# A change to a kernel

A Trainium2 kernel in raw Bass for eight cores. Each change is traced through the code before it is run; then its result is given, and at the end why.

## The inputs

From the reference program:

~~~python
kernel_name = 'mk_seq_postln_d1_jaxref_4096_8fc910'
def setup_inputs(seed: int = 0):
    np.random.seed(seed)
    _w = jnp.asarray
    def _L0_attn_setup():
        import jax, jax.numpy as jnp
        import numpy as np
        import math
        D_MODEL = 2048
        D_STATE = 16
        EXPAND = 2
        D_INNER = D_MODEL * EXPAND
        DT_RANK = math.ceil(D_MODEL / 16)
        BATCH, SEQ_LEN = (2, 512)
        key = jax.random.key(seed)
        ks = jax.random.split(key, 6)
        x = jax.random.normal(ks[0], (BATCH, SEQ_LEN, D_INNER), dtype=jnp.float32)
        A_log = jnp.log(jax.random.uniform(ks[1], (D_INNER, D_STATE), minval=0.5, maxval=16.0, dtype=jnp.float32))
        D = jnp.ones((D_INNER,), dtype=jnp.float32)
        x_proj_w = 0.02 * jax.random.normal(ks[2], (DT_RANK + 2 * D_STATE, D_INNER), dtype=jnp.float32)
        dt_init_std = DT_RANK ** (-0.5)
        dt_proj_w = jax.random.uniform(ks[3], (D_INNER, DT_RANK), minval=-dt_init_std, maxval=dt_init_std, dtype=jnp.float32)
        dt = jnp.exp(jax.random.uniform(ks[4], (D_INNER,), dtype=jnp.float32) * (math.log(0.1) - math.log(0.001)) + math.log(0.001))
        dt = jnp.clip(dt, 0.0001, None)
        dt_proj_b = dt + jnp.log(-jnp.expm1(-dt))
        return {'x': x, 'A_log': A_log, 'D': D, 'x_proj_w': x_proj_w, 'dt_proj_w': dt_proj_w, 'dt_proj_b': dt_proj_b}
    _L0_attn_in = _L0_attn_setup()
    def _L0_ffn_setup():
        import jax, jax.numpy as jnp
        import numpy as np
        QMAX = 127.0
        key = jax.random.key(seed)
        k1, k2 = jax.random.split(key)
        input_act = jax.random.normal(k1, (4, 2048, 4096), dtype=jnp.float32)
        weight = jax.random.normal(k2, (4096, 4096), dtype=jnp.float32) * 0.02
        return {'input_act': input_act, 'weight': weight}
    _L0_ffn_in = _L0_ffn_setup()
    _d = {
        "L0_attn_x": _L0_attn_in["x"],
        "L0_attn_A_log": _L0_attn_in["A_log"],
        "L0_attn_D": _L0_attn_in["D"],
        "L0_attn_x_proj_w": _L0_attn_in["x_proj_w"],
        "L0_attn_dt_proj_w": _L0_attn_in["dt_proj_w"],
        "L0_attn_dt_proj_b": _L0_attn_in["dt_proj_b"],
        "L0_ffn_weight": _L0_ffn_in["weight"],
    }
    _x0 = _d["L0_attn_x"]
    _d["L0_attn_x"] = jax.random.normal(jax.random.fold_in(jax.random.key(seed), 1), (4, 2048, 4096), dtype=_x0.dtype)
    del _x0
    return _d
~~~

## The kernel

This version passes the check below. Parts that the changes do not touch are left out, as marked.

~~~python
from contextlib import ExitStack
import numpy as np
import concourse.bass as bass
import concourse.mybir as mybir
from concourse.bass_utils import run_bass_kernel_spmd
F32 = mybir.dt.float32
BF16 = mybir.dt.bfloat16
F16 = mybir.dt.float16
AF = mybir.ActivationFunctionType
OP = mybir.AluOpType
AX = mybir.AxisListType
MAGIC = 1536.0
EPS = 1e-5
def _build(D, P, L, N, R):
    assert D == 4096 and P == 1024 and L == 1024 and N == 16 and R == 128
    T = P + L
    NT = D // 128
    G = NT * N
    NC8 = L // 128
    XP = R + 2 * N
    NB = D // 128
    NJ = D // 512
    nc = bass.Bass("TRN2", target_bir_lowering=False)
    def dram_in(name, shape, dt=F32):
        return nc.dram_tensor(name, shape, dt, kind="ExternalInput").ap()
    xT = dram_in("xT", [D, T])
    x_own = dram_in("x_own", [L, D])
    alog_in = dram_in("alog", [128, NT * N])
    dvec_in = dram_in("dvec", [128, NT])
    dtb_in = dram_in("dtb", [128, NT])
    xpw_in = dram_in("xpw", [128, NT * XP])
    dtw_in = dram_in("dtw", [R, D])
    W_in = dram_in("W", [D, D])
    identb_in = dram_in("identb", [128, 128], BF16)
# ... lines 35 to 41 stand in the diff
    es = ExitStack()
    with es:
        def sem(name):
# ... lines 45 to 51 stand in the diff
        l_ye = sem("l_ye")
        l_dst = [sem(f"l_dst{k}") for k in range(2)]
        l_W = [sem(f"l_W{k}") for k in range(2)]
        l_dch = [sem(f"l_dch{k}") for k in range(4)]
        l_rst = [sem(f"l_rst{k}") for k in range(4)]
# ... lines 57 to 81 stand in the diff
            return stack.enter_context(nc.psum_tensor(name, [128, cols], dt))
        identb = sb(es, "identb_sb", 128, BF16)
        identh = sb(es, "identh_sb", 128, F16)
        identf = sb(es, "identf_sb", 128)
        eps_sb = sb(es, "eps_sb", 1)
# ... lines 87 to 102 left out
        dtin = sb(esAD, "dtin", T, BF16)
        dtw16 = sb(esAD, "dtw16", D, BF16)
        A_sb = sb(esAD, "A_sb", G)
        dtb = sb(esAD, "dtb_sb", NT)
        dvec = sb(esAD, "dvec_sb", NT)
        esX = ExitStack()
        alog = sb(esX, "alog_sb", G)
        xwf = sb(esX, "xwf", NT * XP)
        xw16 = sb(esX, "xw16", NT * XP, BF16)
        dwf = sb(esX, "dwf", D)
        xld = [sb(esX, f"xld{k}", T) for k in range(4)]
        xb = [sb(esX, f"xb{k}", T, BF16) for k in range(4)]
        ps_dtin = pst(esX, "ps_dtin", T)
        ps_bc = pst(esX, "ps_bc", T)
# ... lines 117 to 147 stand in the diff
        xqT = sb(esF, "xqT", NT * L, BF16)
        slab = [sb(esF, f"slab{k}", NT * 512, BF16) for k in range(2)]
        Wn = [sb(esF, f"Wn{k}", D) for k in range(2)]
        ye = sb(esF, "ye", D, BF16)
        qb = [sb(esF, f"qb{k}", D, F16) for k in range(2)]
# ... lines 153 to 155 left out
        sqj = [sb(esF, f"sqj{k}", 512, BF16) for k in range(2)]
        ps_T = [pst(esF, f"ps_T{k}", 1024, F16) for k in range(2)]
        ps_F = [pst(esF, f"ps_F{k}", 512) for k in range(5)]
        ps_W = pst(esF, "ps_W", 512)
        esF.close()
# ... lines 161 to 174 stand in the diff
            return 2 * b + 1 if b < 4 else b + 8
        def kE(tt, grp):
            return 4 * sE(tt) + grp
        def kW(b, grp):
            return 4 * sW(b) + grp
        blk = es.enter_context(nc.Block())
        @blk.sync
        def _(sp):
# ... lines 183 to 185 left out
            sp.dma_start(out=dvec[:], in_=dvec_in[:]).then_inc(l_small, 16)
            sp.dma_start(out=identb[:], in_=identb_in[:]).then_inc(l_small, 16)
            sp.dma_start(out=identh[:], in_=identh_in[:]).then_inc(l_small, 16)
            sp.dma_start(out=identf[:], in_=identf_in[:]).then_inc(l_small, 16)
            for i in range(NT):
                k = i % 4
                if i >= 4:
                    if i % 2 == 0:
                        sp.wait_ge(v_xc, (i - 4) // 2 + 1)
                    else:
                        sp.wait_ge(a_xc, (i - 4) // 2 + 1)
# ... lines 197 to 234 stand in the diff
                    sp.wait_ge(a_q, tt - 1)
                sp.dma_start(out=xe[tt % 2], in_=x_own[tt * 128 : (tt + 1) * 128, :]).then_inc(l_xe[tt % 2], 16)
            def load_y(tt):
                if tt >= 1:
                    sp.wait_ge(v_z, tt)
                sp.dma_start(out=ye[:], in_=yT_hbm[tt * 128 : (tt + 1) * 128, :]).then_inc(l_ye, 16)
            def load_r(tt):
# ... lines 242 to 249 left out
                sp.dma_start(out=rl[tt % 4][:, 0 : D - 512],
                             in_=r_hbm[tt * 128 : (tt + 1) * 128, 0 : D - 512]).then_inc(l_rl[tt % 4], 16)
            load_x(0)
            sp.wait_ge(l_yst[0], 16 * (NT // 2))
            sp.wait_ge(l_yst[1], 16 * (NT // 2))
# ... lines 255 to 268 left out
        def _(pe):
            pe.wait_ge(v_xw, 1)
            for i in range(NT):
# ... lines 272 to 275 left out
                for c in range(T // 512):
                    pe.matmul(ps_dtin[:, c * 512 : (c + 1) * 512], xw16[:, i * XP : i * XP + R],
                              xb[i % 4][:, c * 512 : (c + 1) * 512], start=(i == 0), stop=(i == NT - 1))
                for c in range(T // 512):
                    mm = pe.matmul(ps_bc[0 : 2 * N, c * 512 : (c + 1) * 512],
                                   xw16[:, i * XP + R : (i + 1) * XP],
# ... lines 282 to 289 stand in the diff
                if i == 0 and c == 0:
                    pe.wait_ge(v_dtin, 1)
                    pe.wait_ge(a_dtin, 1)
                    pe.wait_ge(g_dw, 1)
                if 4 * i + c > 0:
# ... lines 295 to 348 stand in the diff
                if n == 0:
# ... lines 350 to 389 stand in the diff
                        pe.wait_ge(v_ev, k // 2)
                    else:
                        pe.wait_ge(a_ev, k // 2)
            def transpose_q(tt, grp):
# ... lines 394 to 397 left out
                for c in range(8):
                    o = (grp * 8 + c) * 128
                    mm = pe.matmul(ps_T[k % 2][:, c * 128 : (c + 1) * 128], qb[sE(tt) % 2][:, o : o + 128], identh[:],
                                   is_transpose=True, start=True, stop=True)
                mm.then_inc(p_T, 1)
            def transpose_W(b, grp):
# ... lines 404 to 407 left out
                for c in range(8):
                    o = (grp * 8 + c) * 128
                    mm = pe.matmul(ps_T[k % 2][:, c * 128 : (c + 1) * 128], qb[sW(b) % 2][:, o : o + 128], identh[:],
                                   is_transpose=True, start=True, stop=True)
                mm.then_inc(p_T, 1)
            def ffn(jg, tt):
# ... lines 414 to 423 left out
                for kt in range(NT):
                    mm = pe.matmul(ps_F[q % 5][:], xqT[:, kt * L + tt * 128 : kt * L + (tt + 1) * 128],
                                   slab[jg % 2][:, kt * 512 : (kt + 1) * 512], start=(kt == 0), stop=(kt == NT - 1))
                mm.then_inc(p_F, 1)
            def spread_scale(jg):
# ... lines 429 to 431 left out
                for c in range(4):
                    b = 4 * jg + c
                    mm = pe.matmul(ps_W[:, c * 128 : (c + 1) * 128], wsc[:, b : b + 1].to_broadcast([128, 128]),
                                   identf[:], is_transpose=True, start=True, stop=True)
                mm.then_inc(p_w, 1)
# ... lines 437 to 462 left out
        def _(act):
# ... lines 464 to 466 left out
            act.activation(alog[:], alog[:], AF.Exp).then_inc(a_A, 1)
            for i in range(1, NT, 2):
# ... lines 469 to 471 left out
                act.activation(xb[i % 4][:], xld[i % 4][:], AF.Copy).then_inc(a_xc, 1)
            act.wait_ge(p_xproj, NT)
            act.activation(dtin[:, 0:1024], ps_dtin[:, 0:1024], AF.Copy).then_inc(a_dtin, 1)
            def exp_dt(i, c):
                act.wait_ge(p_dtp, 4 * i + c + 1)
                if c % 2 == 0 and 2 * i + c // 2 > 0:
                    act.wait_ge(a_ln, 2 * i + c // 2)
                act.activation(ebuf[:, (c % 2) * 512 : (c % 2 + 1) * 512], ps_dt[:], AF.Exp,
                               bias=dtb[:, i : i + 1]).then_inc(a_exp, 1)
# ... lines 481 to 568 stand in the diff
                    act.wait_ge(p_T, 4 * (sE(tt) - 1))
                act.activation(qb[sE(tt) % 2][:].bitcast(BF16), xe[tt % 2], AF.Square,
                               accum_out=dssq[:, tt : tt + 1]).then_inc(a_ssq, 1)
                act.wait_ge(a_ssq, tt + 1)
                act.activation(dlnv[:, tt : tt + 1], dssq[:, tt : tt + 1], AF.Ln, scale=1.0 / D,
                               bias=eps_sb[:]).then_inc(a_rs, 1)
                act.wait_ge(a_rs, 2 * tt + 1)
                act.activation(drstd[:, tt : tt + 1], dlnv[:, tt : tt + 1], AF.Exp, scale=-0.5).then_inc(a_rs, 1)
            def quant_x(tt):
                act.wait_ge(v_qs, tt + 1)
                act.activation(qb[sE(tt) % 2][:], xe[tt % 2], AF.Copy, scale=dqs[:, tt : tt + 1],
                               bias=MAGIC).then_inc(a_q, 1)
            def quant_W(b):
# ... lines 582 to 584 left out
                act.activation(qb[sW(b) % 2][:], Wn[b % 2][:], AF.Copy, scale=wqs[:, b : b + 1],
                               bias=MAGIC).then_inc(a_wq, 1)
# ... lines 587 to 590 left out
            def evac_q(tt, grp):
                k = kE(tt, grp)
                act.wait_ge(p_T, k + 1)
                dst = bass.AP(xqT, grp * 8 * L + tt * 128, [[NT * L, 128], [L, 8], [1, 128]])
                act.activation(dst, ps_T[k % 2][:].rearrange("p (a b) -> p a b", b=128), AF.Copy,
                               bias=-MAGIC).then_inc(a_ev, 1)
            def evac_W(b, grp):
# ... lines 598 to 602 left out
                dst = bass.AP(slab[(b // 4) % 2], grp * 8 * 512 + (b % 4) * 128, [[NT * 512, 128], [512, 8], [1, 128]])
                act.activation(dst, ps_T[k % 2][:].rearrange("p (a b) -> p a b", b=128), AF.Copy,
                               bias=-MAGIC).then_inc(a_ev, 1)
            def scale_rows(jg):
# ... lines 607 to 609 left out
                act.activation(wscR[jg % 2][:], ps_W[:], AF.Copy).then_inc(a_wr, 1)
            def square_r(q):
                jg, tt = divmod(q, NC8)
# ... lines 613 to 615 left out
                src = rl[tt % 4][:, D - 512 : D] if jg == NJ - 1 else dch[q % 4][:]
                act.activation(sqj[q % 2][:], src, AF.Square, accum_out=rssq[:, q : q + 1]).then_inc(a_sq, 1)
            def final_scale(tt):
                f = tt * 8
                act.wait_ge(v_var, tt + 1)
                act.activation(fst[:, f + 4 : f + 5], fst[:, f + 3 : f + 4], AF.Ln, bias=eps_sb[:]).then_inc(a_fr, 1)
                act.wait_ge(a_fr, 2 * tt + 1)
                act.activation(fst[:, f + 5 : f + 6], fst[:, f + 4 : f + 5], AF.Exp, scale=-0.5).then_inc(a_fr, 1)
# ... lines 624 to 626 left out
            act.wait_ge(g_eps, 1)
# ... lines 628 to 670 left out
        def _(v):
            tiny = [0]
            def step(ins):
                ins.then_inc(v_tiny, 1)
# ... lines 675 to 679 left out
            v.tensor_scalar_mul(A_sb[:], alog[:], -1.0).then_inc(v_A, 1)
# ... lines 681 to 684 left out
                v.tensor_copy(xb[i % 4][:], xld[i % 4][:]).then_inc(v_xc, 1)
            v.wait_ge(p_xproj, NT)
            v.wait_ge(g_dw, 1)
            v.wait_ge(a_A, 1)
# ... lines 689 to 736 stand in the diff
                nc.vector.scalar_tensor_tensor(xe[tt % 2], xe[tt % 2], 1.0, ye[:], OP.mult, OP.add,
                                               accum_out=zsum[:, tt : tt + 1]).then_inc(v_z, 1)
                v.wait_ge(v_z, tt + 1)
                v.tensor_scalar_mul(nmean[:, tt : tt + 1], zsum[:, tt : tt + 1], -1.0 / D).then_inc(v_nm, 1)
            def absmax_d(tt):
                v.wait_ge(g_d, tt + 1)
# ... lines 743 to 747 left out
            def act_scale(tt):
                v.wait_ge(a_rs, 2 * tt + 2)
                nc.vector.scalar_tensor_tensor(asc[:, tt : tt + 1], damax[:, tt : tt + 1], 1.0 / 127.0,
                                               drstd[:, tt : tt + 1], OP.mult, OP.mult).then_inc(v_asc, 1)
# ... lines 752 to 759 left out
            def evac_q(tt, grp):
                k = kE(tt, grp)
                v.wait_ge(p_T, k + 1)
                dst = bass.AP(xqT, grp * 8 * L + tt * 128, [[NT * L, 128], [L, 8], [1, 128]])
                v.tensor_scalar_add(dst, ps_T[k % 2][:].rearrange("p (a b) -> p a b", b=128),
                                    -MAGIC).then_inc(v_ev, 1)
            def evac_W(b, grp):
# ... lines 767 to 771 left out
                dst = bass.AP(slab[(b // 4) % 2], grp * 8 * 512 + (b % 4) * 128, [[NT * 512, 128], [512, 8], [1, 128]])
                v.tensor_scalar_add(dst, ps_T[k % 2][:].rearrange("p (a b) -> p a b", b=128),
                                    -MAGIC).then_inc(v_ev, 1)
            def ffn_out(q):
                jg, tt = divmod(q, NC8)
# ... lines 777 to 781 left out
                nc.vector.scalar_tensor_tensor(o16[q % 2][:], ps_F[q % 5][:], asc[:, tt : tt + 1], wscR[jg % 2][:],
                                               OP.mult, OP.mult).then_inc(v_fo, 1)
                v.wait_ge(l_dch[q % 4], 16 * (q // 4 + 1))
                v.wait_ge(v_fo, q + 1)
                dst = dch[q % 4][:]
                if jg == NJ - 1:
                    dst = rl[tt % 4][:, D - 512 : D]
# ... lines 789 to 794 left out
                nc.vector.scalar_tensor_tensor(dst, dch[q % 4][:], drstd[:, tt : tt + 1], o16[q % 2][:],
                                               OP.mult, OP.add, accum_out=rsum[:, q : q + 1]).then_inc(v_r, 1)
            def final_stats(tt):
# ... lines 798 to 800 left out
                step(v.reduce_sum(fst[:, f : f + 1], bass.AP(rsum, tt, [[NC8 * NJ, 128], [NC8, NJ]]), axis=AX.X))
                step(v.tensor_scalar_mul(fst[:, f : f + 1], fst[:, f : f + 1], 1.0 / D))
                step(v.reduce_sum(fst[:, f + 1 : f + 2], bass.AP(rssq, tt, [[NC8 * NJ, 128], [NC8, NJ]]), axis=AX.X))
                step(v.tensor_tensor(fst[:, f + 2 : f + 3], fst[:, f : f + 1], fst[:, f : f + 1], OP.mult))
                nc.vector.scalar_tensor_tensor(fst[:, f + 3 : f + 4], fst[:, f + 1 : f + 2], 1.0 / D,
                                               fst[:, f + 2 : f + 3], OP.mult, OP.subtract).then_inc(v_var, 1)
            def final_norm(tt):
# ... lines 808 to 810 left out
                v.tensor_scalar(rl[tt % 4], rl[tt % 4], fst[:, f : f + 1], fst[:, f + 5 : f + 6],
                                OP.subtract, OP.mult).then_inc(v_n, 1)
# ... lines 813 to 858 left out
            final_norm(NC8 - 2)
            final_norm(NC8 - 1)
        @blk.gpsimd
        def _(g_):
# ... lines 863 to 904 stand in the diff
                g_.wait_ge(g_d, tt + 1)
                g_.dma_start(out=d_hbm[tt * 128 : (tt + 1) * 128, :], in_=xe[tt % 2]).then_inc(l_dst[tt % 2], 16)
            def load_dch(q):
                jg, tt = divmod(q, NC8)
                if q - 4 >= NC8 * (NJ - 1):
                    g_.wait_ge(v_r, q - 3)
                elif q >= 4:
                    g_.wait_ge(l_rst[q % 4], 16 * (q // 4))
                    g_.wait_ge(a_sq, q - 3)
                g_.wait_ge(l_dst[tt % 2], 16 * (tt // 2 + 1))
                g_.dma_start(out=dch[q % 4][:],
                             in_=bass.AP(d_hbm.tensor, tt * 128 * D + jg * 512, [[D, 128], [1, 512]])
                             ).then_inc(l_dch[q % 4], 16)
            def store_r(q):
                jg, tt = divmod(q, NC8)
                g_.wait_ge(v_r, q + 1)
                g_.dma_start(out=bass.AP(r_hbm.tensor, tt * 128 * D + jg * 512, [[D, 128], [1, 512]]),
# ... lines 922 to 938 left out
def kernel(L0_attn_x, L0_attn_A_log, L0_attn_D, L0_attn_x_proj_w,
# ... lines 940 to 944 left out
    N = A_log.shape[1]
    R = np.asarray(L0_attn_dt_proj_w).shape[1]
    P = Tfull // 2
    L = Tfull // 2
    NT = Dm // 128
    key = (Dm, P, L, N, R)
    if key not in _NC_CACHE:
        _NC_CACHE[key] = _build(Dm, P, L, N, R)
# ... lines 953 to 957 left out
    dvec = by_tile(L0_attn_D)
    dtb = by_tile(L0_attn_dt_proj_b)
    xpw = by_tile(np.asarray(L0_attn_x_proj_w, np.float32).T)
    dtw = np.ascontiguousarray(np.asarray(L0_attn_dt_proj_w, np.float32).T)
    Wm = np.ascontiguousarray(np.asarray(L0_ffn_weight, np.float32))
    identb = np.eye(128, dtype=np.float32).astype(ml_dtypes.bfloat16)
    identh = np.eye(128, dtype=np.float16)
    identf = np.eye(128, dtype=np.float32)
    in_maps = []
    for c in range(8):
        b, h = c // 2, c % 2
        xT = np.zeros((Dm, P + L), np.float32)
        if h == 1:
            xT[:, 0:P] = x[b, 0:P].T
        xT[:, P:] = x[b, h * L : (h + 1) * L].T
        in_maps.append({
            "xT": xT, "x_own": np.ascontiguousarray(x[b, h * L : (h + 1) * L]),
            "alog": alog, "dvec": dvec, "dtb": dtb, "xpw": xpw, "dtw": dtw, "W": Wm,
            "identb": identb, "identh": identh, "identf": identf,
# ... lines 977 to 979 left out
    for c in range(8):
        b, h = c // 2, c % 2
        out[b, h * L : (h + 1) * L] = res.results[c]["out"]
    return out
~~~

## The check

Each version is built for the chip and then run in the instruction-level simulator with its race detector on. The run must end, and the outputs must be finite and agree with the reference within bounds. A version can fail by a data race, a semaphore race, a deadlock, NaN or inf, wrong values, a read of memory that it has not written, or a refusal by the build. The simulator fills memory that was never written with NaN and refuses most reads of bytes that still belong to an earlier tile.

## Change 1, to the kernel above

~~~diff
--- before.py
+++ after.py
@@ -35,7 +35,6 @@
     identh_in = dram_in("identh", [128, 128], F16)
     identf_in = dram_in("identf", [128, 128])
     out_hbm = nc.dram_tensor("out", [L, D], F32, kind="ExternalOutput").ap()
-    c_hbm = nc.dram_tensor("c_st", [N, L], BF16).ap()
     yT_hbm = nc.dram_tensor("yT_st", [L, D], BF16).ap()
     d_hbm = nc.dram_tensor("d_st", [L, D], F32).ap()
     r_hbm = nc.dram_tensor("r_st", [L, D], F32).ap()
@@ -45,7 +44,9 @@
             return es.enter_context(nc.semaphore(name))
         l_small, l_xw, l_dw = sem("l_small"), sem("l_xw"), sem("l_dw")
         l_x = [sem(f"l_x{k}") for k in range(4)]
-        l_cst, l_C = sem("l_cst"), sem("l_C")
+        l_w = [sem(f"l_w{k}") for k in range(5)]
+        l_h = [sem(f"l_h{k}") for k in range(6)]
+        l_u = sem("l_u")
         l_xt = [sem(f"l_xt{k}") for k in range(2)]
         l_yst = [sem(f"l_yst{k}") for k in range(2)]
         l_xe = [sem(f"l_xe{k}") for k in range(2)]
@@ -57,25 +58,24 @@
         l_rl = [sem(f"l_rl{k}") for k in range(4)]
         l_out = [sem(f"l_out{k}") for k in range(4)]
         p_xproj, p_bt = sem("p_xproj"), sem("p_bt")
-        p_dtp, p_tr = sem("p_dtp"), sem("p_tr")
-        p_P, p_O, p_ns = sem("p_P"), sem("p_O"), sem("p_ns")
+        p_dtp, p_c, p_O, p_y = sem("p_dtp"), sem("p_c"), sem("p_O"), sem("p_y")
         p_T, p_F, p_w = sem("p_T"), sem("p_F"), sem("p_w")
         v_xw, v_xc, v_A, v_bc, v_dtin = sem("v_xw"), sem("v_xc"), sem("v_A"), sem("v_bc"), sem("v_dtin")
-        v_BT, v_dg = sem("v_BT"), sem("v_dg")
-        v_R, v_P, v_O = sem("v_R"), sem("v_P"), sem("v_O")
+        v_BT, v_dg, v_dD = sem("v_BT"), sem("v_dg"), sem("v_dD")
+        v_R, v_c, v_O = sem("v_R"), sem("v_c"), sem("v_O")
         v_z, v_nm, v_am, v_qs = sem("v_z"), sem("v_nm"), sem("v_am"), sem("v_qs")
         v_wam, v_wqs, v_ev = sem("v_wam"), sem("v_wqs"), sem("v_ev")
         v_tiny = sem("v_tiny")
         v_asc, v_fo, v_r = sem("v_asc"), sem("v_fo"), sem("v_r")
         v_var, v_n = sem("v_var"), sem("v_n")
         a_A, a_xc, a_dtin = sem("a_A"), sem("a_xc"), sem("a_dtin")
-        a_exp, a_ln, a_dd = sem("a_exp"), sem("a_ln"), sem("a_dd")
-        a_E, a_dA, a_y, a_tr = sem("a_E"), sem("a_dA"), sem("a_y"), sem("a_tr")
+        a_exp, a_ln = sem("a_exp"), sem("a_ln")
+        a_E, a_dA, a_y = sem("a_E"), sem("a_dA"), sem("a_y")
         a_ssq, a_rs, a_q = sem("a_ssq"), sem("a_rs"), sem("a_q")
         a_wr = sem("a_wr")
         a_wq, a_ev, a_sq, a_fr = sem("a_wq"), sem("a_ev"), sem("a_sq"), sem("a_fr")
-        g_dw, g_u, g_x, g_c = sem("g_dw"), sem("g_u"), sem("g_x"), sem("g_c")
-        g_dg, g_d, g_eps = sem("g_dg"), sem("g_d"), sem("g_eps")
+        g_dw, g_up, g_uo, g_x, g_w = sem("g_dw"), sem("g_up"), sem("g_uo"), sem("g_x"), sem("g_w")
+        g_d, g_eps = sem("g_d"), sem("g_eps")
         def sb(stack, name, cols, dt=F32, parts=128):
             return stack.enter_context(nc.sbuf_tensor(name, [parts, cols], dt))
         def pst(stack, name, cols, dt=F32):
@@ -117,31 +117,31 @@
         esX.close()
         esD = ExitStack()
         bcS = sb(esD, "bcS", T, BF16, 32)
-        BT = sb(esD, "BT", 2 * NC8 * 32)
-        diagP = sb(esD, "diagP", N * NC8 * 128, BF16)
-        diagO = sb(esD, "diagO", N * NC8 * 128, BF16)
-        Crep = sb(esD, "Crep", N * L, BF16)
+        BT = sb(esD, "BT", 2 * NC8 * 32, BF16)
+        diagB = sb(esD, "diagB", N * NC8 * 128, BF16)
+        diagC = sb(esD, "diagC", N * NC8 * 128, BF16)
         ones = sb(esD, "ones", P, BF16)
         xt = [sb(esD, f"xt{k}", T) for k in range(2)]
         ebuf = sb(esD, "ebuf", 1024)
-        dts = [sb(esD, f"dts{k}", T) for k in range(2)]
+        dts = [sb(esD, f"dts{k}", T) for k in range(3)]
         tot = [sb(esD, f"tot{k}", 1) for k in range(2)]
-        ubuf = sb(esD, "ubuf", T, BF16)
-        uT = [sb(esD, f"uT{k}", T, BF16) for k in range(2)]
+        up = [sb(esD, f"up{k}", P, BF16) for k in range(2)]
+        uo = sb(esD, "uo", L, BF16)
+        uT = [sb(esD, f"uT{k}", L, BF16) for k in range(2)]
         x16 = [sb(esD, f"x16{k}", L, BF16) for k in range(2)]
         dD = [sb(esD, f"dD{k}", 128, BF16) for k in range(2)]
         Er = [sb(esD, f"Er{k}", P, BF16) for k in range(3)]
+        wr = [sb(esD, f"wr{k}", P, BF16) for k in range(5)]
+        wT = [sb(esD, f"wT{k}", P, BF16) for k in range(5)]
         dAr = [sb(esD, f"dAr{k}", L, BF16) for k in range(3)]
-        hr = [sb(esD, f"hr{k}", L, BF16) for k in range(3)]
-        gr = [sb(esD, f"gr{k}", L, BF16) for k in range(3)]
+        hr = [sb(esD, f"hr{k}", L, BF16) for k in range(6)]
+        hT = [sb(esD, f"hT{k}", L, BF16) for k in range(6)]
         carry = sb(esD, "carry", 2 * N)
-        y16 = sb(esD, "y16", L, BF16)
         yT16 = [sb(esD, f"yT16{k}", L, BF16) for k in range(2)]
-        ps_P = pst(esD, "ps_P", P)
-        ps_O = pst(esD, "ps_O", L)
+        ps_O = [pst(esD, f"ps_O{k}", L) for k in range(2)]
         ps_y = pst(esD, "ps_y", L)
         ps_dt = pst(esD, "ps_dt", 512)
-        ps_tr = pst(esD, "ps_tr", 1024, BF16)
+        ps_c = pst(esD, "ps_c", 512)
         esD.close()
         esAD.close()
         esF = ExitStack()
@@ -161,14 +161,10 @@
         xe = [slab[1][:, k * 2 * D : (k + 1) * 2 * D].bitcast(F32) for k in range(2)]
         rl = [Wn[k][:] for k in range(2)]
         rl += [slab[0][:, k * 2 * D : (k + 1) * 2 * D].bitcast(F32) for k in range(2)]
-        tr_at = {("u", 0, 0): 0, ("u", 0, 1): 1}
-        for i in range(NT):
-            if i >= 1:
-                tr_at[("y", i - 1)] = len(tr_at)
-            if i + 1 < NT:
-                tr_at[("u", i + 1, 0)] = len(tr_at)
-                tr_at[("u", i + 1, 1)] = len(tr_at)
-        tr_at[("y", NT - 1)] = len(tr_at)
+        PL = N + 5
+        y_at = {}
+        for k in range(G):
+            y_at.setdefault(k - k % N + max(k % N + 3, 5 + (k % N) // 2), []).append(k)
         def sE(tt):
             return 2 * tt if tt < 4 else tt + 4
         def sW(b):
@@ -197,38 +193,53 @@
                 sp.dma_start(out=xld[k][:], in_=xT[i * 128 : (i + 1) * 128, :]).then_inc(l_x[k], 16)
                 if i == 3:
                     sp.dma_start(out=dwf[:], in_=dtw_in[:]).then_inc(l_dw, 16)
-            sp.wait_ge(v_bc, 1)
-            sp.dma_start(out=c_hbm[:], in_=bcS[N : 2 * N, P:T]).then_inc(l_cst, 16)
             sp.wait_ge(p_xproj, NT)
             sp.wait_ge(g_dw, 1)
             for i in range(2):
                 sp.dma_start(out=xt[i][:], in_=xT[i * 128 : (i + 1) * 128, :]).then_inc(l_xt[i], 16)
-            sp.wait_ge(l_cst, 16)
-            for q in range(4):
+            def by_piece(t):
+                return t[:].rearrange("p (c d) -> p c d", d=128)
+            def turn_u(i):
+                sp.wait_ge(g_uo, i + 1)
+                if i >= 2:
+                    sp.wait_ge(p_O, N * (i - 1))
+                sp.dma_start(out=by_piece(uT[i % 2]), in_=uo[:], transpose=True).then_inc(l_u, 16)
+            def turn_w(p):
+                sp.wait_ge(g_w, p + 1)
+                if p >= 5:
+                    sp.wait_ge(p_c, p - 4)
+                sp.dma_start(out=by_piece(wT[p % 5]), in_=wr[p % 5][:], transpose=True).then_inc(l_w[p % 5], 16)
+            def turn_h(g):
+                sp.wait_ge(v_O, g + 1)
+                if g >= 6:
+                    sp.wait_ge(p_y, g - 5)
+                sp.dma_start(out=by_piece(hT[g % 6]), in_=hr[g % 6][:], transpose=True).then_inc(l_h[g % 6], 16)
+            def store_y(i):
+                sp.wait_ge(a_y, i + 1)
                 sp.dma_start(
-                    out=Crep[:, q * 4 * L : (q + 1) * 4 * L],
-                    in_=bass.AP(c_hbm.tensor, q * 4 * L, [[0, 128], [1, 4 * L]]),
-                ).then_inc(l_C, 16)
-            for i in range(NT):
-                if i + 2 < NT:
-                    sp.wait_ge(g_x, i + 1)
-                    sp.dma_start(out=xt[i % 2][:],
-                                 in_=xT[(i + 2) * 128 : (i + 3) * 128, :]).then_inc(l_xt[i % 2], 16)
-                if i >= 1:
-                    sp.wait_ge(a_tr, tr_at[("y", i - 1)] + 1)
-                    sp.dma_start(
-                        out=bass.AP(yT_hbm.tensor, (i - 1) * 128, [[D, 128], [128 * D, NC8], [1, 128]]),
-                        in_=yT16[(i - 1) % 2][:],
-                    ).then_inc(l_yst[(i - 1) % 2], 16)
-            i = NT - 1
-            sp.wait_ge(a_tr, tr_at[("y", i)] + 1)
-            sp.dma_start(
-                out=bass.AP(yT_hbm.tensor, i * 128, [[D, 128], [128 * D, NC8], [1, 128]]),
-                in_=yT16[i % 2][:],
-            ).then_inc(l_yst[i % 2], 16)
-            sp.wait_ge(v_O, G)
-            sp.wait_ge(g_c, G)
-            sp.wait_ge(p_ns, G)
+                    out=bass.AP(yT_hbm.tensor, i * 128, [[D, 128], [128 * D, NC8], [1, 128]]),
+                    in_=yT16[i % 2][:],
+                ).then_inc(l_yst[i % 2], 16)
+            turn_u(0)
+            for p in range(PL):
+                turn_w(p)
+            sp.wait_ge(g_x, 1)
+            sp.dma_start(out=xt[0][:], in_=xT[2 * 128 : 3 * 128, :]).then_inc(l_xt[0], 16)
+            for g in range(G):
+                i, n = divmod(g, N)
+                if g + PL < G:
+                    turn_w(g + PL)
+                turn_h(g)
+                if n == 6 and i >= 1:
+                    store_y(i - 1)
+                if n == 8 and i + 1 < NT:
+                    turn_u(i + 1)
+                if n == 9 and i + 3 < NT:
+                    sp.wait_ge(g_x, i + 2)
+                    sp.dma_start(out=xt[(i + 3) % 2][:],
+                                 in_=xT[(i + 3) * 128 : (i + 4) * 128, :]).then_inc(l_xt[(i + 3) % 2], 16)
+            store_y(NT - 1)
+            sp.wait_ge(a_y, NT)
             def load_x(tt):
                 if tt >= 2:
                     sp.wait_ge(l_dst[tt % 2], 16 * (tt // 2))
@@ -282,8 +293,9 @@
                                    xb[i % 4][:, c * 512 : (c + 1) * 512], start=(i == 0), stop=(i == NT - 1))
                 mm.then_inc(p_xproj, 1)
             pe.wait_ge(v_bc, 1)
+            ps_bt = ps_c[:].bitcast(BF16)
             for c in range(2 * NC8):
-                mm = pe.matmul(ps_tr[:, c * 32 : (c + 1) * 32], bcS[:, c * 128 : (c + 1) * 128],
+                mm = pe.matmul(ps_bt[:, c * 32 : (c + 1) * 32], bcS[:, c * 128 : (c + 1) * 128],
                                identb[0:32, 0:32], is_transpose=True, start=True, stop=True)
             mm.then_inc(p_bt, 1)
             def dt_proj(i, c):
@@ -295,54 +307,30 @@
                     pe.wait_ge(a_exp, 4 * i + c)
                 pe.matmul(ps_dt[:], dtw16[:, i * 128 : (i + 1) * 128], dtin[:, c * 512 : (c + 1) * 512],
                           start=True, stop=True).then_inc(p_dtp, 1)
-            def transpose_u(i, half):
-                at = tr_at[("u", i, half)]
-                if at == 0:
+            def last_state(p):
+                i, n = divmod(p, N)
+                if p == 0:
                     pe.wait_ge(v_BT, 1)
-                else:
-                    pe.wait_ge(a_tr, at)
-                pe.wait_ge(g_u, 2 * i + half + 1)
+                if n == 0 and i >= 2:
+                    pe.wait_ge(v_c, i - 1)
+                pe.wait_ge(l_w[p % 5], 16 * (p // 5 + 1))
+                o = (i % 2) * N + n
                 for c in range(NC8):
-                    mm = pe.matmul(ps_tr[:, c * 128 : (c + 1) * 128],
-                                   ubuf[:, half * P + c * 128 : half * P + (c + 1) * 128], identb[:],
-                                   is_transpose=True, start=True, stop=True)
-                mm.then_inc(p_tr, 1)
-            def transpose_y(i):
-                pe.wait_ge(a_tr, tr_at[("y", i)])
-                pe.wait_ge(a_y, i + 1)
-                for c in range(NC8):
-                    mm = pe.matmul(ps_tr[:, c * 128 : (c + 1) * 128], y16[:, c * 128 : (c + 1) * 128],
-                                   identb[:], is_transpose=True, start=True, stop=True)
-                mm.then_inc(p_tr, 1)
-            def dbx_prefix(g):
+                    mm = pe.matmul(ps_c[:, o : o + 1], wT[p % 5][:, c * 128 : (c + 1) * 128],
+                                   BT[:, c * 32 + n : c * 32 + n + 1], start=(c == 0), stop=(c == NC8 - 1))
+                mm.then_inc(p_c, 1)
+            def scan_input(g):
                 i, n = divmod(g, N)
                 if n == 0:
-                    pe.wait_ge(a_tr, tr_at[("u", i, 0)] + 1)
+                    pe.wait_ge(l_u, 16 * (i + 1))
                 if i == 0:
-                    pe.wait_ge(v_dg, n + 1)
-                if g >= 1:
-                    pe.wait_ge(v_P, g)
+                    pe.wait_ge(v_dg, 2 * n + 1)
+                if g >= 2:
+                    pe.wait_ge(v_O, g - 1)
                 for c in range(NC8):
                     o = (n * NC8 + c) * 128
-                    mm = pe.matmul(ps_P[:, c * 128 : (c + 1) * 128], uT[i % 2][:, c * 128 : (c + 1) * 128],
-                                   diagP[:, o : o + 128], start=True, stop=True)
-                mm.then_inc(p_P, 1)
-            def dbx_own(g):
-                i, n = divmod(g, N)
-                if n == 0:
-                    pe.wait_ge(a_tr, tr_at[("u", i, 1)] + 1)
-                if i == 0:
-                    if n < 8:
-                        pe.wait_ge(v_dg, N + n + 1)
-                    else:
-                        pe.wait_ge(g_dg, n - 7)
-                if g >= 1:
-                    pe.wait_ge(v_O, g)
-                for c in range(NC8):
-                    o = (n * NC8 + c) * 128
-                    mm = pe.matmul(ps_O[:, c * 128 : (c + 1) * 128],
-                                   uT[i % 2][:, P + c * 128 : P + (c + 1) * 128],
-                                   diagO[:, o : o + 128], start=True, stop=True)
+                    mm = pe.matmul(ps_O[g % 2][:, c * 128 : (c + 1) * 128], uT[i % 2][:, c * 128 : (c + 1) * 128],
+                                   diagB[:, o : o + 128], start=True, stop=True)
                 mm.then_inc(p_O, 1)
             def sum_states(g):
                 i, n = divmod(g, N)
@@ -350,40 +338,36 @@
                     if i >= 1:
                         pe.wait_ge(a_y, i)
                     pe.wait_ge(g_x, i + 1)
-                    pe.wait_ge(a_dd, i + 1)
-                    for c in range(L // 512):
-                        pe.matmul(ps_y[:, c * 512 : (c + 1) * 512], dD[i % 2][:],
-                                  x16[i % 2][:, c * 512 : (c + 1) * 512], start=True, stop=False)
-                pe.wait_ge(g_c, g + 1)
-                for c in range(L // 512):
-                    mm = pe.matmul(ps_y[:, c * 512 : (c + 1) * 512], identb[:],
-                                   gr[g % 3][:, c * 512 : (c + 1) * 512], start=False, stop=(n == N - 1))
-                mm.then_inc(p_ns, 1)
+                    pe.wait_ge(v_dD, i + 1)
+                    for c in range(NC8):
+                        pe.matmul(ps_y[:, c * 128 : (c + 1) * 128], x16[i % 2][:, c * 128 : (c + 1) * 128],
+                                  dD[i % 2][:], start=(c % 4 == 0), stop=False)
+                if i == 0:
+                    pe.wait_ge(v_dg, 2 * n + 2)
+                pe.wait_ge(l_h[g % 6], 16 * (g // 6 + 1))
+                for c in range(NC8):
+                    o = (n * NC8 + c) * 128
+                    mm = pe.matmul(ps_y[:, c * 128 : (c + 1) * 128], diagC[:, o : o + 128],
+                                   hT[g % 6][:, c * 128 : (c + 1) * 128], start=False, stop=(n == N - 1))
+                mm.then_inc(p_y, 1)
             for c in range(4):
                 dt_proj(0, c)
-            transpose_u(0, 0)
-            transpose_u(0, 1)
-            dbx_prefix(0)
-            for g in range(G):
+            for c in range(4):
+                dt_proj(1, c)
+            for p in range(PL - 3):
+                last_state(p)
+            scan_input(0)
+            for g in range(G + 3):
                 i, n = divmod(g, N)
                 if g + 1 < G:
-                    dbx_prefix(g + 1)
-                dbx_own(g)
-                if g >= 2:
-                    sum_states(g - 2)
-                if i + 1 < NT:
-                    if n in (1, 3, 5, 7):
-                        dt_proj(i + 1, n // 2)
-                    if n == 9:
-                        transpose_u(i + 1, 0)
-                    if n == 12:
-                        transpose_u(i + 1, 1)
-                if n == 6 and i >= 1:
-                    transpose_y(i - 1)
-            sum_states(G - 2)
-            sum_states(G - 1)
-            transpose_y(NT - 1)
-            pe.wait_ge(a_tr, len(tr_at))
+                    scan_input(g + 1)
+                if g + PL - 3 < G:
+                    last_state(g + PL - 3)
+                for k in y_at.get(g, []):
+                    sum_states(k)
+                if i + 2 < NT and n in (0, 1, 4, 5):
+                    dt_proj(i + 2, (0, 1, 4, 5).index(n))
+            pe.wait_ge(a_y, NT)
             def free_T(k):
                 if k >= 2:
                     if k % 2 == 0:
@@ -481,88 +465,72 @@
             def ln_dt(i, half):
                 act.wait_ge(a_exp, 4 * i + 2 * half + 2)
                 if half == 0:
-                    act.activation(dts[i % 2][:, 0:P], ebuf[:], AF.Ln, bias=1.0,
+                    if i >= 2:
+                        act.wait_ge(v_R, i - 1)
+                    if i >= 3:
+                        act.wait_ge(a_E, N * (i - 2))
+                    act.activation(dts[i % 3][:, 0:P], ebuf[:], AF.Ln, bias=1.0,
                                    accum_out=tot[i % 2][:]).then_inc(a_ln, 1)
                 else:
-                    act.activation(dts[i % 2][:, P:T], ebuf[:], AF.Ln, bias=1.0).then_inc(a_ln, 1)
-            def diag_D(i):
-                if i >= 2:
-                    act.wait_ge(p_ns, N * (i - 2) + 1)
-                act.activation(dD[i % 2][:], identb[:], AF.Copy, scale=dvec[:, i : i + 1]).then_inc(a_dd, 1)
-            def evac_u(i, half):
-                act.wait_ge(p_tr, tr_at[("u", i, half)] + 1)
-                if i >= 2:
-                    if half == 0:
-                        act.wait_ge(p_P, N * (i - 1))
-                    else:
-                        act.wait_ge(p_O, N * (i - 1))
-                act.activation(uT[i % 2][:, half * P : (half + 1) * P], ps_tr[:], AF.Copy).then_inc(a_tr, 1)
-            def evac_y(i):
-                act.wait_ge(p_ns, N * (i + 1))
-                if i >= 1:
-                    act.wait_ge(p_tr, tr_at[("y", i - 1)] + 1)
-                act.activation(y16[:], ps_y[:], AF.Copy).then_inc(a_y, 1)
-            def evac_yT(i):
-                act.wait_ge(p_tr, tr_at[("y", i)] + 1)
-                if i >= 2:
-                    act.wait_ge(l_yst[i % 2], 16 * (i // 2))
-                act.activation(yT16[i % 2][:], ps_tr[:], AF.Copy).then_inc(a_tr, 1)
-            def decay_prefix(g):
-                i, n = divmod(g, N)
+                    if i >= 3:
+                        act.wait_ge(a_dA, N * (i - 2))
+                        act.wait_ge(g_uo, i - 2)
+                    act.activation(dts[i % 3][:, P:T], ebuf[:], AF.Ln, bias=1.0).then_inc(a_ln, 1)
+            def prepare(i):
+                exp_dt(i, 0)
+                exp_dt(i, 1)
+                ln_dt(i, 0)
+                exp_dt(i, 2)
+                exp_dt(i, 3)
+                ln_dt(i, 1)
+            def decay_prefix(p):
+                i, n = divmod(p, N)
                 if n == 0:
                     act.wait_ge(v_R, i + 1)
-                if g >= 3:
-                    act.wait_ge(v_P, g - 2)
-                act.activation(Er[g % 3][:], dts[i % 2][:, 0:P], AF.Exp,
-                               scale=A_sb[:, g : g + 1]).then_inc(a_E, 1)
+                if p >= 3:
+                    act.wait_ge(g_w, p - 2)
+                act.activation(Er[p % 3][:], dts[i % 3][:, 0:P], AF.Exp,
+                               scale=A_sb[:, p : p + 1]).then_inc(a_E, 1)
             def decay_own(g):
                 i, n = divmod(g, N)
                 if n == 0:
                     act.wait_ge(a_ln, 2 * i + 2)
                 if g >= 3:
                     act.wait_ge(v_O, g - 2)
-                act.activation(dAr[g % 3][:], dts[i % 2][:, P:T], AF.Exp,
+                act.activation(dAr[g % 3][:], dts[i % 3][:, P:T], AF.Exp,
                                scale=A_sb[:, g : g + 1]).then_inc(a_dA, 1)
+            def evac_y(i):
+                act.wait_ge(p_y, N * (i + 1))
+                if i >= 2:
+                    act.wait_ge(l_yst[i % 2], 16 * (i // 2))
+                act.activation(yT16[i % 2][:], ps_y[:], AF.Copy).then_inc(a_y, 1)
             act.wait_ge(v_dtin, 1)
             act.wait_ge(g_dw, 1)
             act.wait_ge(v_A, 1)
-            exp_dt(0, 0)
-            exp_dt(0, 1)
-            ln_dt(0, 0)
-            exp_dt(0, 2)
-            exp_dt(0, 3)
-            ln_dt(0, 1)
-            diag_D(0)
-            evac_u(0, 0)
-            evac_u(0, 1)
-            decay_prefix(0)
-            decay_prefix(1)
+            prepare(0)
+            for p in range(5):
+                decay_prefix(p)
+            prepare(1)
+            for p in range(5, PL):
+                decay_prefix(p)
             decay_own(0)
+            decay_own(1)
             for g in range(G):
                 i, n = divmod(g, N)
                 if g + 2 < G:
-                    decay_prefix(g + 2)
-                if g + 1 < G:
-                    decay_own(g + 1)
-                if i >= 1 and n == 2:
+                    decay_own(g + 2)
+                if g + PL < G:
+                    decay_prefix(g + PL)
+                if i >= 1 and n == 4:
                     evac_y(i - 1)
-                if i >= 1 and n == 7:
-                    evac_yT(i - 1)
-                if i + 1 < NT:
-                    if n in (2, 4, 6, 8):
-                        exp_dt(i + 1, n // 2 - 1)
-                    if n == 4:
-                        ln_dt(i + 1, 0)
-                    if n == 8:
-                        ln_dt(i + 1, 1)
-                    if n == 10:
-                        evac_u(i + 1, 0)
-                    if n == 11:
-                        diag_D(i + 1)
-                    if n == 13:
-                        evac_u(i + 1, 1)
+                if i + 2 < NT:
+                    if n in (1, 2, 5, 6):
+                        exp_dt(i + 2, (1, 2, 5, 6).index(n))
+                    if n == 3:
+                        ln_dt(i + 2, 0)
+                    if n == 7:
+                        ln_dt(i + 2, 1)
             evac_y(NT - 1)
-            evac_yT(NT - 1)
             def row_scale(tt):
                 act.wait_ge(g_d, tt + 1)
                 if sE(tt) >= 2:
@@ -689,48 +657,58 @@
             v.tensor_copy(bcS[:], ps_bc[0:32, :]).then_inc(v_bc, 1)
             v.tensor_copy(dtin[:, 1024:T], ps_dtin[:, 1024:T]).then_inc(v_dtin, 1)
             v.wait_ge(p_bt, 1)
-            v.tensor_copy(BT[:], ps_tr[:, 0:512]).then_inc(v_BT, 1)
-            v.wait_ge(v_BT, 1)
             v.memset(ones[:], 1.0)
-            for n in range(N):
-                for c in range(NC8):
-                    o = (n * NC8 + c) * 128
-                    ins = v.tensor_scalar_mul(diagP[:, o : o + 128], identb[:], BT[:, c * 32 + n : c * 32 + n + 1])
-                ins.then_inc(v_dg, 1)
-            for n in range(8):
-                for c in range(NC8):
-                    o = (n * NC8 + c) * 128
-                    k = (NC8 + c) * 32 + n
-                    ins = v.tensor_scalar_mul(diagO[:, o : o + 128], identb[:], BT[:, k : k + 1])
-                ins.then_inc(v_dg, 1)
+            v.tensor_copy(BT[:], ps_c[:].bitcast(BF16)[:, 0:512]).then_inc(v_BT, 1)
             def reverse_sum(i):
                 v.wait_ge(a_ln, 2 * i + 1)
-                v.wait_ge(g_u, 2 * i + 1)
-                nc.vector.tensor_tensor_scan(dts[i % 2][:, 0:P], ones[:], dts[i % 2][:, 0:P], tot[i % 2][:],
+                v.wait_ge(g_up, i + 1)
+                nc.vector.tensor_tensor_scan(dts[i % 3][:, 0:P], ones[:], dts[i % 3][:, 0:P], tot[i % 2][:],
                                              OP.mult, OP.subtract).then_inc(v_R, 1)
-            def last_state(g):
-                v.wait_ge(a_E, g + 1)
-                v.wait_ge(p_P, g + 1)
-                nc.vector.scalar_tensor_tensor(Er[g % 3][:], Er[g % 3][:], 1.0, ps_P[:], OP.mult, OP.mult,
-                                               accum_out=carry[:, g % 32 : g % 32 + 1]).then_inc(v_P, 1)
+            def diagonals(n):
+                eye = bass.AP(identb, 0, [[128, 128], [0, NC8], [1, 128]])
+                for k, dst in ((n, diagB), (N + n, diagC)):
+                    col = bass.AP(BT, NC8 * 32 + k, [[2 * NC8 * 32, 128], [32, NC8], [0, 128]])
+                    v.tensor_tensor(dst[:, n * L : (n + 1) * L].rearrange("p (c t) -> p c t", t=128), eye, col,
+                                    OP.mult).then_inc(v_dg, 1)
+            def diag_D(i):
+                if i >= 2:
+                    v.wait_ge(p_y, N * (i - 2) + 1)
+                v.tensor_scalar_mul(dD[i % 2][:], identb[:], dvec[:, i : i + 1]).then_inc(v_dD, 1)
+            def take_carry(i):
+                v.wait_ge(p_c, N * (i + 1))
+                if i >= 2:
+                    v.wait_ge(v_O, N * (i - 1))
+                o = (i % 2) * N
+                v.tensor_copy(carry[:, o : o + N], ps_c[:, o : o + N]).then_inc(v_c, 1)
             def scan(g):
+                i, n = divmod(g, N)
                 v.wait_ge(a_dA, g + 1)
                 v.wait_ge(p_O, g + 1)
-                if g >= 3:
-                    v.wait_ge(g_c, g - 2)
-                v.wait_ge(v_P, g + 1)
-                nc.vector.tensor_tensor_scan(hr[g % 3][:], dAr[g % 3][:], ps_O[:], carry[:, g % 32 : g % 32 + 1],
+                if g >= 6:
+                    v.wait_ge(l_h[g % 6], 16 * (g // 6))
+                if n == 0:
+                    v.wait_ge(v_c, i + 1)
+                o = g % (2 * N)
+                nc.vector.tensor_tensor_scan(hr[g % 6][:], dAr[g % 3][:], ps_O[g % 2][:], carry[:, o : o + 1],
                                              OP.mult, OP.add).then_inc(v_O, 1)
-            v.wait_ge(v_dg, N + 8)
+            v.wait_ge(v_BT, 1)
             reverse_sum(0)
-            last_state(0)
+            for n in range(12):
+                diagonals(n)
+            reverse_sum(1)
+            for n in range(12, N):
+                diagonals(n)
+            diag_D(0)
+            take_carry(0)
             for g in range(G):
                 i, n = divmod(g, N)
-                if g + 1 < G:
-                    last_state(g + 1)
                 scan(g)
-                if n == 8 and i + 1 < NT:
-                    reverse_sum(i + 1)
+                if n == 8 and i + 2 < NT:
+                    reverse_sum(i + 2)
+                if n == 10 and i + 1 < NT:
+                    diag_D(i + 1)
+                if n == 15 and i + 1 < NT:
+                    take_carry(i + 1)
             def add_y(tt):
                 v.wait_ge(l_xe[tt % 2], 16 * (tt // 2 + 1))
                 v.wait_ge(l_ye, 16 * (tt + 1))
@@ -863,42 +841,47 @@
             g_.memset(eps_sb[:], EPS).then_inc(g_eps, 1)
             g_.wait_ge(l_dw, 16)
             g_.tensor_copy(dtw16[:], dwf[:]).then_inc(g_dw, 1)
-            def make_u(i, half):
-                g_.wait_ge(a_ln, 2 * i + half + 1)
-                if half == 0:
-                    g_.wait_ge(l_xt[i % 2], 16 * (i // 2 + 1))
+            def prefix_u(i):
+                g_.wait_ge(a_ln, 2 * i + 1)
+                g_.wait_ge(l_xt[i % 2], 16 * (i // 2 + 1))
+                if i >= 2:
+                    g_.wait_ge(g_w, N * (i - 1))
+                g_.tensor_tensor(up[i % 2][:], dts[i % 3][:, 0:P], xt[i % 2][:, 0:P], OP.mult).then_inc(g_up, 1)
+            def own_u(i):
+                g_.wait_ge(a_ln, 2 * i + 2)
                 if i >= 1:
-                    g_.wait_ge(p_tr, tr_at[("u", i - 1, half)] + 1)
-                g_.tensor_tensor(ubuf[:, half * P : (half + 1) * P], dts[i % 2][:, half * P : (half + 1) * P],
-                                 xt[i % 2][:, half * P : (half + 1) * P], OP.mult).then_inc(g_u, 1)
+                    g_.wait_ge(l_u, 16 * i)
+                g_.tensor_tensor(uo[:], dts[i % 3][:, P:T], xt[i % 2][:, P:T], OP.mult).then_inc(g_uo, 1)
             def cast_x(i):
                 if i >= 2:
-                    g_.wait_ge(p_ns, N * (i - 2) + 1)
+                    g_.wait_ge(p_y, N * (i - 2) + 1)
                 g_.tensor_copy(x16[i % 2][:], xt[i % 2][:, P:T]).then_inc(g_x, 1)
-            make_u(0, 0)
-            make_u(0, 1)
+            def weigh(p):
+                i, n = divmod(p, N)
+                g_.wait_ge(a_E, p + 1)
+                if n == 0:
+                    g_.wait_ge(g_up, i + 1)
+                if p >= 5:
+                    g_.wait_ge(l_w[p % 5], 16 * (p // 5))
+                g_.tensor_tensor(wr[p % 5][:], Er[p % 3][:], up[i % 2][:], OP.mult).then_inc(g_w, 1)
+            prefix_u(0)
+            own_u(0)
+            for p in range(5):
+                weigh(p)
+            prefix_u(1)
             cast_x(0)
-            g_.wait_ge(v_BT, 1)
-            for n in range(8, N):
-                for c in range(NC8):
-                    o = (n * NC8 + c) * 128
-                    k = (NC8 + c) * 32 + n
-                    ins = g_.tensor_scalar(diagO[:, o : o + 128], identb[:], BT[:, k : k + 1], 1.0, OP.mult, OP.mult)
-                ins.then_inc(g_dg, 1)
-            g_.wait_ge(l_C, 64)
+            for p in range(5, PL):
+                weigh(p)
             for g in range(G):
                 i, n = divmod(g, N)
-                g_.wait_ge(v_O, g + 1)
-                if g >= 3:
-                    g_.wait_ge(p_ns, g - 2)
-                g_.tensor_tensor(gr[g % 3][:], hr[g % 3][:], Crep[:, n * L : (n + 1) * L], OP.mult).then_inc(g_c, 1)
-                if i + 1 < NT:
-                    if n == 5:
-                        make_u(i + 1, 0)
-                    if n == 9:
-                        make_u(i + 1, 1)
-                    if n == 10:
-                        cast_x(i + 1)
+                if g + PL < G:
+                    weigh(g + PL)
+                if n == 4 and i + 2 < NT:
+                    prefix_u(i + 2)
+                if n == 6 and i + 1 < NT:
+                    own_u(i + 1)
+                if n == 7 and i + 1 < NT:
+                    cast_x(i + 1)
             def centre(tt):
                 g_.wait_ge(v_nm, tt + 1)
                 g_.tensor_scalar(xe[tt % 2], xe[tt % 2], 1.0, nmean[:, tt : tt + 1], OP.mult, OP.add).then_inc(g_d, 1)
~~~

### Trace

1. Hunks in order (G = 512, PL = 21, NC8 = 8).
- DRAM and semaphores: `c_hbm` dropped; new `l_w[5]`, `l_h[6]`, `l_u`, `p_c`, `p_y`, `v_dD`, `v_c`, `g_up`, `g_uo`, `g_w`.
- Buffers: `BT` becomes bf16; new `diagB/C`, `dts[3]`, `up`, `uo`, `wr/wT[5]`, `hr/hT[6]`; PSUM `ps_O[2]`, `ps_y`, `ps_dt`, `ps_c`.
- `y_at` schedule replaces `tr_at`.
- SP: DMA transposes `turn_u/w/h`, `store_y`, `xt` reloads.
- PE: B/C transposes into `ps_c`, `last_state` into `ps_c[:, o]`, `scan_input`, `sum_states`.
- ACT: `prepare`, both decays, `evac_y`.
- DVE: `diagonals`, `diag_D`, `take_carry`, `scan`.
- Pool: `prefix_u`, `own_u`, `cast_x`, `weigh`.

2. PSUM space: 2×2 banks + 2 + 1 + 1 = 8 banks, exactly the limit. `ps_c` is 512 fp32, one bank.

3. SBUF bytes per partition in `esD`: bcS 4096, BT 1024, diags 65536, ones 2048, xt 16384, ebuf 4096, dts 24576, tot 8, up 4096, uo 2048, uT 4096, x16 4096, dD 512, Er 6144, wr+wT 20480, dAr 6144, hr+hT 24576, carry 128, yT16 4096. The sum is 194184, which is 3072 above the old 191112. Printed `esAD` tensors add 14592 and the constants 1028, giving 209804 of about 212992. Lines 87 to 102 are left out, so the last 3188 bytes cannot be accounted for.

4. New operands. The transposes are issued from SP, are bf16, write SBUF and span 128 partitions, which meets the constraints in the Trainium skill, "DMA: Bandwidth & Descriptors". They form one stream, so the two-stream corruption does not arise. On the 3-D destination form `p c d` the Trainium skill does not say. Pool's new instructions touch SBUF only. `scan` has one PSUM tensor input. In `eye` and `col`, dim 0 steps one full row (128 and 512 elements).

5. DMA semaphores: can two DMAs share a count?
- `turn_u(i)` needs `g_uo ≥ i+1`, and `own_u(i)` needed `l_u ≥ 16*i`, so one is in flight at a time.
- `turn_w(5)` needs `g_w ≥ 6`, and `weigh(5)` needed `l_w[0] ≥ 16`.
- `turn_h(6)` needs `v_O ≥ 7`, and `scan(6)` needed `l_h[0] ≥ 16`.
- Destination reuse is held by `p_c ≥ p-4`, `p_y ≥ g-5` and `p_O ≥ N*(i-1)`, each matching its ring depth.

6. Progress in the prologue. `turn_w(20)` needs `p_c ≥ 16`; PE issues `last_state(0..17)` first. `last_state(16)` needs `weigh(16)`, hence `decay_prefix(16)`, hence `v_R ≥ 2`. `reverse_sum(1)` needs `a_ln ≥ 3` and `g_up ≥ 2`. `prepare(1)` follows `decay_prefix(4)` (needs `g_w ≥ 2`), its `dt_proj(1, c)` precede every `last_state`, and `prefix_u(1)` follows `weigh(4)`. Every producer comes first.

7. Progress in the loop. `y_at` places n = 0,1 at trip +5, n = 2,3 at +6, n = 4 at +7 and n = 15 at +18.
- SP trip g needs `last_state(g+16)` (PE trip g−2) and `sum_states(g−6)` (PE trip g−1 at the latest).
- PE trip g needs `turn_w(g+18)` (SP trip g−3) and `turn_h(k)` with k ≤ g−3.
- Middle, i = 1: `sum_states(15)` runs at PE trip 18, `evac_y(0)` at ACT trip 20, and `sum_states(16)` at PE trip 21 meets `a_y ≥ 1`.
- Last: k = 511 lands at trip 514, inside `range(G + 3)`, so `p_y` reaches 512 for `evac_y(31)`.
No cycle appears.

8. Accumulation bits. `ps_y` uses `start=(c % 4 == 0)`: one start per bank, disjoint columns, later matmuls without start. In `ps_c` each column's eight matmuls finish before the next start, which clears bits and leaves data. The layout is [t, d] both for `x16ᵀ·dD` and for `diagC`·`hT`, as `store_y` expects. By the bits, the sums are sound.

9. `ps_c`, first use: DVE copies `BT` from it with `.then_inc(v_BT, 1)`, and `last_state(0)` has `pe.wait_ge(v_BT, 1)`. That pair is ordered.

10. `ps_c`, carry read. Is the DVE read kept apart from PE writes to the same bank?
- Read: `v.tensor_copy(carry[:, o : o + N], ps_c[:, o : o + N])` after `v.wait_ge(p_c, N * (i + 1))`. For i = 0 this is columns 0..15, all 128 partitions, released at `p_c ≥ 16`.
- Write: `last_state(16)` and `last_state(17)` follow at once and write columns 16 and 17 of the same bank, all partitions.
- Their waits: p = 16 gives i = 1, n = 0, and `if n == 0 and i >= 2: pe.wait_ge(v_c, i - 1)` is skipped. Only `l_w[1] ≥ 64` and `l_w[2] ≥ 64` remain. Those trace back through `weigh`, `decay_prefix` and `reverse_sum(1)`, all of which precede `take_carry(0)`.
- Reverse direction: the DVE's earlier waits (`p_bt`, `a_ln`, `g_up`) say nothing about `p_c` beyond 16.
- The first PE wait that implies `take_carry(0)` finished is `v_O ≥ 1` in `scan_input(2)`, trip 1, since `scan(0)` waits on `v_c ≥ 1`. So `last_state(18)` in trip 0 is unordered as well.
The Trainium skill, "PSUM — Partial Sum Buffer", states that two engines on one bank and quadrant collide even at disjoint columns, and that the guard must be by bank, not address. The read and three matmul groups share the bank with nothing between them.

11. The same pair later. `take_carry(1)` follows `scan(15)`, needs `p_c ≥ 32`, and reads columns 16..31. `last_state(32)` at PE trip 14 waits `v_c ≥ 1`, which covers only `take_carry(0)`, and writes column 0. `last_state(33)` and `(34)` follow at trips 15 and 16, behind `v_O ≥ 15` and `16` at most, which do not cover `take_carry(1)`. The ping-pong protects bytes, not the bank, and the gap recurs per tile. Only `take_carry(31)` is free of it, because `last_state(511)` is the final writer.

12. Remaining places, briefly.
- `ps_O[g % 2]` are separate bank pairs, guarded by `v_O ≥ g-1` and `p_O ≥ g+1`.
- `dts[i % 3]` rewrites wait on `a_E`, `a_dA ≥ N*(i-2)` and `g_uo ≥ i-2`; `tot` waits on `v_R ≥ i-1`.
- `Er` waits `g_w ≥ p-2`, `up` waits `g_w ≥ N*(i-1)`, `carry` waits `v_O ≥ N*(i-1)`.
- `diagB/C` counts 2n+1 and 2n+2 match the two increments per `diagonals(n)`.
- The removed tail waits on `v_O`, `g_c`, `p_ns` give way to `a_y ≥ NT`, which implies `p_y = 512`, every `turn_h`, every scan, and through `v_c` every `last_state` and `weigh`.

13. Weighing. The missing order between `take_carry(0)` and `last_state(16..18)` on the `ps_c` bank follows from printed lines, holds on every schedule, and is met at the end of the prologue. A build refusal over the tight SBUF margin or the transpose form would come earlier but rests on unseen lines. The forecast is a data race in the form of a PSUM bank conflict on `ps_c`.

Verdict before the run: it fails with a data race (chance of passing: 24 in 100).

### Result

The version failed with a data race.

~~~text
PsumBankConflict: PSUM bank conflict (core 0): PE WRITE(ps_c) and the earlier DVE READ(ps_c) both use PSUM bank 7, partitions 0-31, and nothing orders them: the earlier instruction is DVE instruction #58 and engine PE is only synchronized with DVE instructions through #48.
Prior Instruction I-25546 : DVE TensorCopy out=[dt.float32@carry_set:[[32, 128], [1, 16]]] in=[dt.float32@ps_c_set:[[512, 128], [1, 16]]]  update:S[v_c]++1
Current Instruction I-3937 :  PE Matmult out=[dt.float32@ps_c_set+16:[[512, 128], [1, 1]]] in=[dt.bfloat16@BT_set:[[512, 128], [1, 1]], dt.bfloat16@wT1_set:[[1024, 128], [1, 128]]] start_tensor_calc=True stop_tensor_calc=False tile_size=(128, 128) tile_position=(0, 0) 
~~~

## Why change 1 failed

Another version passed the same check. Against the failing version:

~~~diff
--- before.py
+++ after.py
@@ -162,7 +162,9 @@
         rl = [Wn[k][:] for k in range(2)]
         rl += [slab[0][:, k * 2 * D : (k + 1) * 2 * D].bitcast(F32) for k in range(2)]
         PL = N + 5
-        y_at = {}
+        y_at, c_at = {}, {}
+        for p in range(PL - 3, G):
+            c_at.setdefault(p - PL + 3 + (p % N == 0), []).append(p)
         for k in range(G):
             y_at.setdefault(k - k % N + max(k % N + 3, 5 + (k % N) // 2), []).append(k)
         def sE(tt):
@@ -311,8 +313,8 @@
                 i, n = divmod(p, N)
                 if p == 0:
                     pe.wait_ge(v_BT, 1)
-                if n == 0 and i >= 2:
-                    pe.wait_ge(v_c, i - 1)
+                if n == 0 and i >= 1:
+                    pe.wait_ge(v_c, i)
                 pe.wait_ge(l_w[p % 5], 16 * (p // 5 + 1))
                 o = (i % 2) * N + n
                 for c in range(NC8):
@@ -348,7 +350,8 @@
                 for c in range(NC8):
                     o = (n * NC8 + c) * 128
                     mm = pe.matmul(ps_y[:, c * 128 : (c + 1) * 128], diagC[:, o : o + 128],
-                                   hT[g % 6][:, c * 128 : (c + 1) * 128], start=False, stop=(n == N - 1))
+                                   hT[g % 6][:, c * 128 : (c + 1) * 128], start=False,
+                                   stop=(n == N - 1 and c % 4 == 3))
                 mm.then_inc(p_y, 1)
             for c in range(4):
                 dt_proj(0, c)
@@ -361,8 +364,8 @@
                 i, n = divmod(g, N)
                 if g + 1 < G:
                     scan_input(g + 1)
-                if g + PL - 3 < G:
-                    last_state(g + PL - 3)
+                for p in c_at.get(g, []):
+                    last_state(p)
                 for k in y_at.get(g, []):
                     sum_states(k)
                 if i + 2 < NT and n in (0, 1, 4, 5):
@@ -707,7 +710,7 @@
                     reverse_sum(i + 2)
                 if n == 10 and i + 1 < NT:
                     diag_D(i + 1)
-                if n == 15 and i + 1 < NT:
+                if n == 13 and i + 1 < NT:
                     take_carry(i + 1)
             def add_y(tt):
                 v.wait_ge(l_xe[tt % 2], 16 * (tt // 2 + 1))
~~~

The rule is from the Trainium skill, "PSUM — Partial Sum Buffer": two engines in one bank and quadrant must be ordered, even at disjoint columns. The message applies that rule and agrees with it.

`take_carry(0)` (I-25546) reads `ps_c` columns 0 to 15 after `p_c ≥ 16`. I-3937 is the first matmul of `last_state(16)`: column 16, `wT1`, same bank 7. Its guard `if n == 0 and i >= 2: pe.wait_ge(v_c, i - 1)` is skipped at i = 1. For later tiles it lags by one, protecting reused columns only.

PE's newest knowledge of DVE comes via `l_w[1]`, `g_w`, `a_E`, `v_R ≥ 2`; its direct waits, such as `v_BT`, cover earlier instructions. Instruction #48 is likely `reverse_sum(1)`: eight `diagonals` writes, `diag_D(0)` and the copy lead to #58.

The repair's `if n == 0 and i >= 1: pe.wait_ge(v_c, i)` is a cure: each tile's matmuls start after the previous carry read, which also closes the repeat on later tiles. `c_at` and `n == 13` delay that first `last_state` by one trip from p = 32 on and move the copy two scans earlier, likely to shorten the stall; the wait alone was not run. The carry copy out of `ps_c` and the `last_state` matmuls into it are both new in change 1.

On a chip an overlap in time raises `PSUM_COLLISION` (status 1004) and can corrupt the carry read; not run.

The trace in hindsight. Step 10 decided it, naming the reported pair by the real cause. One phrase there is false: "all of which precede `take_carry(0)`". Only `reverse_sum(1)` is ordered before it; `weigh(16)` and `decay_prefix(16)` are not, since the copy waits only for `p_c ≥ 16`. The finding stands.

Step 11's repeat on later tiles follows from the code, was not reached in the run, and is absent from the passing version. Step 3 rested on left-out allocations, and step 4 left the 3-D transpose destination open. The build accepted both, which for the transpose form does not settle how it behaves on the chip.

To carry over. When a change splits one PSUM bank into column halves that PE fills while another engine reads, check that each write group waits for the latest read of that bank, not only for the read of the columns it reuses. Check also the first trips, where an `i >= 2` guard is skipped.
